# A change to a kernel

A Trainium2 kernel in raw Bass. Each change is traced through the code before it is run; then its result is given, and at the end why.

## The inputs

From the reference program:

~~~python
kernel_name = 'mk_seq_postln_d1_jaxref_r4_6ea101'
~~~

The reference program's inputs, by name, type and shape:

~~~text
L0_attn_u: float32 [1, 4096, 512]
L0_attn_W_in: float32 [512, 2320]
L0_attn_conv_w: float32 [4, 1280]
L0_attn_conv_b: float32 [1280]
L0_attn_dt_bias: float32 [16]
L0_attn_A_log: float32 [16]
L0_attn_D: float32 [16]
L0_attn_norm_scale: float32 [1024]
L0_attn_W_out: float32 [1024, 512]
L0_ffn_W_up: float32 [2048, 512]
L0_ffn_b_up: float32 [2048]
L0_ffn_W_down: float32 [256, 2048]
L0_ffn_b_down: float32 [256]
L0_ffn_W_q: float32 [1024, 256]
L0_ffn_keys: float32 [8, 64, 2, 64]
L0_ffn_down_embed: float32 [4096, 256]
L0_ffn_up_embed: float32 [4096, 512]
~~~

## The kernel

This version passes the check below. Parts that the changes do not touch are left out, as marked.

~~~python
from contextlib import ExitStack
import numpy as np
import concourse.bass as bass
from concourse import mybir
F32 = mybir.dt.float32
U32 = mybir.dt.uint32
ALU = mybir.AluOpType
ACT = mybir.ActivationFunctionType
AX = mybir.AxisListType
P = 128
T = 4096
D = 512
DI = 1024
NS = 128
NH = 16
HD = 64
TAPS = 4
CONV = DI + 2 * NS
DPROJ = 2 * DI + 2 * NS + NH
# ... lines 20 to 26 left out
ROW = DP + D
NT = T // P
KD = D // P
# ... lines 30 to 36 left out
PICKS = EH * TOP
NG = 2 * EH
DTB = 8
EPS = 1e-5
BANK = 512
BUFS = 4
GROUPS = ("DD", "PPPD", "DD", "DDD", "PPD", "DDD", "PD", "DDD", "PDDD", "DDD", "DDD", "PDDD", "PDD", "PPPD", "PP", "PD", "PPPPD", "D", "PDD", "PPPPD", "D", "DD")
# ... lines 44 to 47 left out
KINDS = "".join(GROUPS)
PE_ROWS = [k for k in range(PICKS) if KINDS[k] == "P"]
DVE_ROWS = [k for k in range(PICKS) if KINDS[k] == "D"]
NPR = len(PE_ROWS)
# ... lines 52 to 54 left out
def build(nc, uT, u, W_in, W_out, W_upT, W_downT, W_q, keysT, embed, consts, iota8, conv_w, conv_b,
          dt_bias, A_log, D_cols, norm_cols, b_up, b_down, out):
    with ExitStack() as ctx:
        def sb(name, shape, dt=F32):
            return ctx.enter_context(nc.sbuf_tensor(name, shape, dt))
        def sem(name):
            return ctx.enter_context(nc.semaphore(name))
        w_in = sb("w_in", [P, KD, DPROJ])
        w_out = sb("w_out", [P, KX, D])
# ... lines 64 to 67 left out
        ident, later, upto, ones = (cst[:, n, :] for n in range(4))
# ... lines 69 to 75 left out
        small = sb("small", [P, 3, NH])
        steps = sb("steps", [P, NT, NH])
        epsc = sb("epsc", [P, 1])
        ring = sb("ring", [P, RING, ROW])
        ut = sb("ut", [P, D])
        h = sb("h", [P, DP])
        raw = sb("raw", [P, KC, TAPS - 1 + P])
# ... lines 83 to 89 stand in the diff
        xdt = sb("xdt", [P, DI])
        xdec = sb("xdec", [P, DI])
        state = sb("state", [P, DI])
        x1 = sb("x1", [P, D])
        st6 = sb("st6", [P, 6])
        mv = sb("mv", [P, 2])
        sm = sb("sm", [P, 8])
# ... lines 97 to 104 left out
        hcur = sb("hcur", [P, DP])
        acc = sb("acc", [P, 2, D])
        zp = sb("zp", [P, PICKS])
# ... lines 108 to 117 stand in the diff
        btok, cbm = bcb[:, 0, :], bcb[:, 1, :]
        xskip = raw[:, 0:KX, TAPS - 1:]
        y = xdt
        yT = xdec
        h1T = seg
        u_tok = zs[:, D:DI]
        x1T = zs[:, 0:D].rearrange("p (k c) -> p k c", k=KD)
# ... lines 125 to 131 stand in the diff
        Y_BANKS, ST_BANKS, YT_BANKS, OP, XBC_BANKS = (6, 7), (4, 1), (2, 0), 6, (7, 2, 0)
        X1T, UP_BANKS, DOWN, HT, SIM_BANKS, SUM, BACK = 6, (4, 1, 7, 2), 6, 6, (7, 6), 5, 2
        running = bank[3]
# ... lines 135 to 139 left out
        u_stage = [stage[:, a:a + DTB * D].rearrange("p (t k c) -> p t k c", t=DTB, k=KD) for a in (WQ_END, 0)]
        KEY_BANKS, dt_banks = (0, 1, 2, 4), (3, 5)
        dt_stage = [acc[:, 1, :], x1[:, :]]
        soft_buf = {0: [acc[:, 0, n * P:(n + 1) * P] for n in range(3)],
                    1: [acc[:, 0, 0:3 * P], acc[:, 1, 0:3 * P], scaled[:, 0, 0:3 * P]]}
        soft_tiles = {0: slice(0, DTB), 1: slice(DTB, NT)}
        w_small, wdt_in, wz_in = sem("w_small"), sem("wdt_in"), sem("wz_in")
        w_in_in, w_out_in, w_up_in, w_down_in, wq_in = (
            sem(n) for n in ("w_in_in", "w_out_in", "w_up_in", "w_down_in", "wq_in"))
        ublk_in, ut_in, utok_in = [sem("ublk_in0"), sem("ublk_in1")], sem("ut_in"), sem("utok_in")
        row_in = [sem(f"row_in{n}") for n in range(RING)]
        out_done = sem("out_done")
        zeroed, const_made, expa_made = sem("zeroed"), sem("const_made"), sem("expa_made")
        keyw_mm, keyw_out = sem("keyw_mm"), sem("keyw_out")
        dt_mm, dt_copied, dt_turned, dt_raw, dt_act, dt_dve = (
            sem(n) for n in ("dt_mm", "dt_copied", "dt_turned", "dt_raw", "dt_act", "dt_dve"))
        xbc_mm, z_mm, seg_mm, xT_mm, cb_mm, yoff_mm, y_mm, st_mm = (
            sem(n) for n in ("xbc_mm", "z_mm", "seg_mm", "xT_mm", "cb_mm", "yoff_mm", "y_mm", "st_mm"))
        yT_mm, op_mm, x1T_mm, h1_mm, hp_mm, hT_mm, sim_mm, row_pe, back_mm = (
            sem(n) for n in ("yT_mm", "op_mm", "x1T_mm", "h1_mm", "hp_mm", "hT_mm", "sim_mm", "row_pe", "back_mm"))
        hist_ok, raw_ok, tap_ok, xc_ok, z_ok, am_ok, e_ok, dec_ok = (
# ... lines 161 to 171 stand in the diff
                             "row_used", "sum_ok", "r2_ok", "o_ok"))
        block = ctx.enter_context(nc.Block())
        @block.sync
        def _(sp):
            def load_u_block(b):
                sp.dma_start(u_stage[b % 2], uT[b * DTB:(b + 1) * DTB].rearrange("t p (k c) -> p t k c", k=KD))\
# ... lines 178 to 185 left out
            for b in range(2, NT // DTB):
                sp.wait_ge(dt_mm, 2 * b - 2)
                load_u_block(b)
            sp.wait_ge(y_ok, 2)
            sp.dma_start(u_tok, u[0]).then_inc(utok_in, 16)
            def load_ut(i):
                sp.wait_ge(z_mm, 2 * i)
                sp.dma_start(ut[:, :], uT[bass.ds(i, 1)].rearrange("t p c -> p (t c)")).then_inc(ut_in, 16)
            def load_u(i):
                sp.wait_ge(y_ok, 2 * i + 2)
                sp.dma_start(u_tok, u[bass.ds(i, 1)].rearrange("t p c -> p (t c)")).then_inc(utok_in, 16)
            def store(t):
                sp.wait_ge(o_ok, t + 1)
                sp.dma_start(out[bass.ds(t, 1)].rearrange("t p c -> p (t c)"), obuf).then_inc(out_done, 16)
# ... lines 200 to 202 left out
            for i in range(2, NT - 1):
# ... lines 204 to 206 left out
            load_u(NT - 1)
            store(NT - 3)
            store(NT - 2)
            store(NT - 1)
            sp.wait_ge(out_done, 16 * NT + 16)
        @block.gpsimd
        def _(pool):
            pool.memset(epsc[:, :], EPS).then_inc(zeroed, 1)
            pool.memset(smb[:, :], 0.0).then_inc(out_done, 16)
            pool.memset(state[:, :], 0.0).then_inc(zeroed, 1)
            pool.memset(raw[:, :, 0:TAPS - 1], 0.0).then_inc(zeroed, 1)
            def gathers(t, half, first):
                pool.wait_ge(idx_ok, t + 1)
                for k in range(PICKS):
                    j, of = (k - RING, t) if k >= RING else (max(range(k, PICKS, RING)), t - 1)
                    if k >= RING or not first:
                        if j in PE_ROWS:
                            pool.wait_ge(scaled_ok, NPR * of + PE_ROWS.index(j) + 1)
                        else:
                            pool.wait_ge(row_used, len(DVE_ROWS) * of + DVE_ROWS.index(j) + 1)
                    pool.indirect_dma_start(
                        out=ring[:, k % RING, :], out_offset=None, in_=embed,
                        in_offset=bass.IndirectOffsetOnAxis(ap=idx[:, half, k:k + 1], axis=0))\
                        .then_inc(row_in[k % RING], 16)
            gathers(0, 0, True)
            for j in range(0, (NT - 2) // 2):
                gathers(2 * j + 1, 1, False)
                gathers(2 * j + 2, 0, False)
            gathers(NT - 1, 1, False)
        @block.tensor
        def _(pe):
# ... lines 238 to 246 left out
            def dt_proj(b):
# ... lines 248 to 250 left out
                for half in range(2):
                    for k in range(KD):
                        m = pe.matmul(bank[dt_banks[half]][0:NH, :].rearrange("p (t c) -> p t c", t=DTB // 2),
                                      w_in[:, k, DPROJ - NH:DPROJ],
                                      u_stage[b % 2][:, half * DTB // 2:(half + 1) * DTB // 2, k, :],
                                      start=(k == 0), stop=(k == KD - 1))
                    m.then_inc(dt_mm, 1)
            def turn_dt(b):
                pe.wait_ge(dt_copied, 2 * b + 2)
                for j in range(DTB):
                    at = dt_stage[j // (DTB // 2)]
                    col = j % (DTB // 2) * P
                    m = pe.transpose(bank[dt_banks[0]][:, j * NH:(j + 1) * NH], at[0:NH, col:col + P],
                                     ident[0:NH, 0:NH])
# ... lines 265 to 270 left out
            def xbc_proj(i, first, part):
# ... lines 272 to 275 left out
                elif not first:
                    pe.wait_ge(st_ok, 2 * i - 1 + part)
# ... lines 278 to 282 left out
            def turn_xbc(i, first, part):
                pe.wait_ge(xr_ok, 3 * i + part + 1)
                if not first:
                    if part == 0:
                        pe.wait_ge(y_ok, 2 * i)
                    else:
                        pe.wait_ge(yT_ok, 2 * i)
                    if XBC_BANKS[part] == BACK and i > 2:
                        pe.wait_ge(sum_ok, 3 * i - 8)
                for c in range(4 * part, min(4 * part + 4, KC)):
                    m = pe.transpose(bank[XBC_BANKS[part]][:, (c % 4) * P:(c % 4 + 1) * P], seg[:, c, :], ident)
# ... lines 294 to 301 left out
            def step_sums(i, b):
# ... lines 303 to 305 left out
                pe.matmul(bank[SEG_BANKS[b]][:, :], later, seg[:, 4 * b:4 * b + 4, :],
                          start=True, stop=True).then_inc(seg_mm, 1)
            def turn_x(i):
                pe.wait_ge(xc_ok, i + 1)
                for c in range(KX):
                    if c % 4 == 0:
                        pe.wait_ge(e_ok, 4 * i + 1 + c // 4)
                    m = pe.transpose(bank[XT_BANKS[c // 4]][:, (c % 4) * P:(c % 4 + 1) * P], xc[:, c, :], ident)
                    if c % 4 == 3:
                        m.then_inc(xT_mm, 1)
# ... lines 316 to 324 stand in the diff
                    pe.wait_ge(zeroed, 3)
                else:
                    pe.wait_ge(st_ok, 2 * i)
                pe.wait_ge(e_ok, 4 * i + 4)
                for b in range(2):
                    if b == 1:
                        pe.wait_ge(dec_ok, 4 * i + 4)
                    m = pe.matmul(bank[YOFF_BANKS[b]][:, :], xc[:, KX + 1, :], state[:, b * BANK:(b + 1) * BANK],
                                  start=True, stop=True)
                m.then_inc(yoff_mm, 1)
            def y_diag(i, first, b):
                if b == 0:
# ... lines 337 to 339 left out
                    pe.wait_ge(xdt_ok, 2 * i + 2)
                    pe.wait_ge(g_ok, i + 1)
                at = bank[Y_BANKS[b]]
                for c in range(4 * b, 4 * b + 4):
                    col = (c % 4) * P
                    pe.matmul(at[:, col:col + P], xskip[:, c, :], ident, start=(c % 4 == 0), stop=False,
                              is_transpose=True, skip_group_check=True)
                    for hh in (2 * c, 2 * c + 1):
                        m = pe.matmul(at[:, col + hh % 2 * HD:col + hh % 2 * HD + HD], seg[:, hh, :],
                                      xdt[:, hh * HD:(hh + 1) * HD], start=False,
                                      stop=(c % 4 == 3 and hh % 2 == 1), skip_group_check=True)
                if b == 1:
                    m.then_inc(y_mm, 1)
# ... lines 353 to 359 stand in the diff
                pe.wait_ge(y_ok, 2 * i + 2)
                for c in range(KX):
                    m = pe.transpose(bank[YT_BANKS[c // 4]][:, (c % 4) * P:(c % 4 + 1) * P], y[:, c * P:(c + 1) * P],
                                     ident)
                    if c % 4 == 3:
                        m.then_inc(yT_mm, 1)
            def out_proj(i, first, b):
                if first and b == 0:
                    pe.wait_ge(const_made, KX)
                pe.wait_ge(yT_ok, 2 * i + b + 1)
                for c in range(4 * b, 4 * b + 4):
                    m = pe.matmul(bank[OP][:, :], yT[:, c * P:(c + 1) * P], w_out[:, c, :],
                                  start=(c == 0), stop=(c == KX - 1))
                if b == 1:
                    m.then_inc(op_mm, 1)
# ... lines 375 to 381 stand in the diff
                    if first:
                        pe.wait_ge(w_up_in, 16)
                    pe.wait_ge(x1T_ok, i + 1)
                if b < 2:
                    pe.wait_ge(st_ok, 2 * i + b + 1)
# ... lines 387 to 392 left out
            def turn_up(i, b):
                pe.wait_ge(h1_copied, 4 * i + b + 1)
                for c in range(4):
                    m = pe.transpose(bank[UP_BANKS[b]][:, c * P:(c + 1) * P], h1[:, b % 2, c * P:(c + 1) * P], ident)
                m.then_inc(h1_turned, 1)
            def down_proj(i, b, first, ahead):
# ... lines 399 to 401 left out
                pe.wait_ge(h1_ok, 4 * i + b + 1)
# ... lines 403 to 407 left out
            def turn_h(i, ahead):
                pe.wait_ge(h_ok, i + 1)
                for c in range(KP):
                    m = pe.transpose(bank[HT][:, c * P:(c + 1) * P], h[:, c * P:(c + 1) * P], ident)
                m.then_inc(hT_mm, 1)
            def key_scores(i, b):
                if b == 0:
                    pe.wait_ge(hT_ok, i + 1)
# ... lines 416 to 419 left out
            def weighted(t, g, first):
                for k in rows_of(g, "P"):
                    n = PE_ROWS.index(k)
                    pe.wait_ge(scaled_ok, NPR * t + n + 1)
                    if n == 0 and not first:
                        pe.wait_ge(turned_ok, t)
                    for c in range(KD):
                        m = pe.matmul(bank[SUM][:, c * P:(c + 1) * P], scaled[:, (NPR * t + n) % BUFS, c * P:(c + 1) * P],
                                      ident, start=(n == 0 and c == 0), stop=(n == NPR - 1 and c == KD - 1),
                                      is_transpose=True, skip_group_check=True)
                    m.then_inc(row_pe, 1)
            def turn_back(t):
                pe.wait_ge(turned_ok, t + 1)
                for c in range(KD):
                    m = pe.transpose(bank[BACK][:, c * P:(c + 1) * P], turned[:, c * P:(c + 1) * P], ident)
                m.then_inc(back_mm, 1)
            def tile(i, first, ahead):
                def old(*which):
                    for g in which:
                        if not first:
                            weighted(i - 1, g, False)
                def new(*which):
                    for g in which:
# ... lines 443 to 527 left out
            for i in range(1, NT - 1):
                tile(i, False, True)
            tile(NT - 1, False, False)
            for g in range(NEW, NGRP):
                weighted(NT - 1, g, False)
            turn_back(NT - 1)
        @block.scalar
        def _(act):
            w_in_k = W_in.rearrange("(k p) n -> p k n", p=P)
            act.dma_start(w_in[:, :, DPROJ - NH:DPROJ], w_in_k[:, :, DPROJ - NH:DPROJ]).then_inc(wdt_in, 16)
            act.dma_start(small[:, 0, :], dt_bias).then_inc(w_small, 16)
            act.dma_start(small[:, 1, :], A_log).then_inc(w_small, 16)
# ... lines 540 to 549 left out
            def copy_dt(b):
                for half in range(2):
                    act.wait_ge(dt_mm, 2 * b + half + 1)
                    act.activation(dt_stage[half][0:NH, :], bank[dt_banks[half]][0:NH, :], ACT.Copy).then_inc(dt_copied, 1)
            def soft_parts(n):
                act.wait_ge(dt_raw, 1 if n == 0 else NT // DTB)
                act.activation(soft_buf[n][0].rearrange("p (t c) -> p t c", c=NH), steps[:, soft_tiles[n], :], ACT.Abs)\
                    .then_inc(dt_act, 1)
                act.wait_ge(dt_act, 2 * n + 1)
                act.activation(soft_buf[n][0], soft_buf[n][0], ACT.Exp, scale=-1.0).then_inc(dt_act, 1)
# ... lines 560 to 562 left out
            act.activation(small[:, 2, :], small[:, 1, :], ACT.Exp).then_inc(expa_made, 1)
            soft_parts(0)
            act.wait_ge(zeroed, 3)
            def coefs(t, g):
# ... lines 567 to 569 left out
                for k in range(FIRST[g], FIRST[g + 1]):
                    m = act.activation(coef[:, k:k + 1], prob_v[:, k:k + 1], ACT.Silu, scale=zp[:, k:k + 1])
                m.then_inc(coef_ok, 1)
                mine = rows_of(g, "P")
                if mine:
                    act.wait_ge(coef_ok, NGRP * t + g + 1)
                for k in mine:
# ... lines 577 to 579 left out
                    act.activation(scaled[:, n % BUFS, :], ring[:, k % RING, DP:ROW], ACT.Copy, scale=coef[:, k:k + 1])\
                        .then_inc(scaled_ok, 1)
            def sum_out(t):
# ... lines 583 to 589 stand in the diff
                act.wait_ge(xr_mm, 3 * i + part + 1)
                n = min(4, KC - 4 * part)
                act.activation(seg[:, 4 * part:4 * part + n, :],
                               bank[XR_BANKS[part]][:, 0:n * P].rearrange("p (a c) -> p a c", a=n), ACT.Copy)\
                    .then_inc(xr_ok, 1)
            def inputs(i, b):
# ... lines 596 to 601 left out
                act.activation(raw[:, 4 * b:4 * b + n, TAPS - 1:],
                               at[:, 0:n * P].rearrange("p (a c) -> p a c", a=n), ACT.Copy).then_inc(raw_ok, 1)
                for c in range(4 * b, 4 * b + n):
                    m = act.activation(xc[:, c, :], at[:, (c % 4) * P:(c % 4 + 1) * P], ACT.Identity,
                                       bias=cbias[:, c:c + 1], scale=taps[:, c, TAPS - 1:TAPS])
                m.then_inc(tap_ok, 1)
            def conv_silu(i):
                act.wait_ge(conv_ok, PARTS * 3 * (i + 1))
                act.activation(xc[:, :, :], xc[:, :, :], ACT.Silu).then_inc(xc_ok, 1)
                act.activation(raw[:, :, 0:TAPS - 1], raw[:, :, P:P + TAPS - 1], ACT.Copy).then_inc(hist_ok, 1)
            def skip_term(i):
                act.wait_ge(xc_ok, i + 1)
                act.wait_ge(hist_ok, i + 1)
                for c in range(KX):
# ... lines 616 to 626 stand in the diff
                act.wait_ge(z_mm, 2 * i + b + 1)
                if b == 0 and not first:
                    act.wait_ge(sim_mm, 2 * i)
                act.activation(zs[:, b * BANK:(b + 1) * BANK], bank[Z_BANKS[b]][:, :], ACT.Silu).then_inc(z_ok, 1)
            def decays(i, first):
                for b, at in enumerate(SEG_BANKS):
                    act.wait_ge(seg_mm, 4 * i + b + 1)
# ... lines 634 to 639 stand in the diff
                if not first:
                    act.wait_ge(st_mm, 2 * i)
# ... lines 642 to 661 stand in the diff
                    if b == 0:
                        act.wait_ge(st_mm, 2 * i + 2)
                    act.activation(yT[:, b * BANK:(b + 1) * BANK], bank[YT_BANKS[b]][:, :], ACT.Identity).then_inc(yT_ok, 1)
            def gated_squares(i):
                act.wait_ge(yT_mm, 2 * i + 2)
                act.activation(y[:, :], y[:, :], ACT.Square, accum_out=sm[:, 0:1]).then_inc(sq_ok, 1)
            def gated_rms(i):
# ... lines 669 to 675 stand in the diff
                act.activation(x1T, bank[X1T][:, :].rearrange("p (a c) -> p a c", a=KD), ACT.Copy).then_inc(x1T_ok, 1)
            def up_copy(i, b):
                act.wait_ge(h1_mm, 4 * i + b + 1)
                if 4 * i + b >= 2:
                    act.wait_ge(h1_turned, 4 * i + b - 1)
                act.activation(h1[:, b % 2, :], bank[UP_BANKS[b]][:, :], ACT.Copy).then_inc(h1_copied, 1)
            def up_silu(i, b):
                act.wait_ge(h1_turned, 4 * i + b + 1)
                for c in range(4 * b, 4 * b + 4):
                    m = act.activation(h1T[:, c, :], bank[UP_BANKS[b]][:, (c % 4) * P:(c % 4 + 1) * P], ACT.Silu,
                                       bias=bup[:, c:c + 1])
                m.then_inc(h1_ok, 1)
            def turn_h(i):
                act.wait_ge(hT_mm, i + 1)
                act.activation(hT, bank[HT][:, 0:DP].rearrange("p (a c) -> p a c", a=KP), ACT.Copy).then_inc(hT_ok, 1)
            def soft_exp(i):
                act.wait_ge(soft_ok, 4 * i + 1)
                act.activation(raised[:, :, :], raised[:, :, :], ACT.Exp).then_inc(exp_ok, 1)
            def back_sqrt(t):
                act.wait_ge(sum_ok, 3 * t + 3)
                act.activation(smb[:, 0:1], mvb[:, 1:2], ACT.Sqrt, bias=epsc[:, :]).then_inc(ln2_ok, 1)
            def hand_over(i, first):
                act.wait_ge(h_ok, i + 1)
# ... lines 699 to 709 stand in the diff
                        if not first:
                            coefs(i - 1, g)
                def new(*which):
                    for g in which:
# ... lines 714 to 723 left out
                    inputs(i + 1, 1)
                    inputs(i + 1, 2)
                old(7)
# ... lines 727 to 733 stand in the diff
                old(9)
                up_copy(i, 3)
                up_silu(i, 2)
# ... lines 737 to 740 left out
                if ahead:
                    masked_steps(i + 1, range(0, NH // 4), False)
                    conv_silu(i + 1)
                    masked_steps(i + 1, range(NH // 4, NH // 2), False)
                    masked_steps(i + 1, range(NH // 2, 3 * NH // 4), False)
                old(13)
                if ahead:
                    masked_steps(i + 1, range(3 * NH // 4, NH), False)
# ... lines 749 to 754 left out
                    decays(i + 1, False)
                soft_exp(i)
                old(16)
# ... lines 758 to 777 stand in the diff
                new(1, 2)
                if ahead:
                    gated_rms(i + 1)
                if not first:
                    back_sqrt(i - 1)
# ... lines 783 to 788 stand in the diff
                inputs(0, b)
            masked_steps(0, range(NH), True)
            conv_silu(0)
            gate(0, True, 0)
            gate(0, True, 1)
            act.dma_start(w_up[:, :, :], W_upT.rearrange("(k p) n -> p k n", p=P)).then_inc(w_up_in, 16)
            act.dma_start(w_down[:, :, :], W_downT.rearrange("(k p) n -> p k n", p=P)).then_inc(w_down_in, 16)
# ... lines 796 to 804 stand in the diff
            gated_rms(0)
# ... lines 806 to 811 stand in the diff
            tile(NT - 1, False, False)
            for g in range(NEW, NGRP):
# ... lines 814 to 819 stand in the diff
                dve.wait_ge(keyw_mm, c + 1)
                dve.tensor_copy(w_key[:, c // 2, (c % 2) * BANK:(c % 2 + 1) * BANK], bank[KEY_BANKS[c]][:, :])\
                    .then_inc(keyw_out, 1)
            dve.wait_ge(w_small, 160)
            def raw_dt(b):
                dve.wait_ge(dt_turned, b + 1)
                dve.tensor_tensor(steps[:, b * DTB:(b + 1) * DTB, :],
                                  bank[dt_banks[0]][:, 0:DTB * NH].rearrange("p (t n) -> p t n", n=NH),
                                  small[:, 0:1, :].to_broadcast([P, DTB, NH]), ALU.add).then_inc(dt_raw, 1)
            def softplus(n):
                e, p, r = soft_buf[n]
                x = steps[:, soft_tiles[n], :].rearrange("p a b -> p (a b)")
# ... lines 832 to 837 left out
                dve.tensor_tensor(r, e, r, ALU.mult).then_inc(dt_dve, 1)
                dve.wait_ge(dt_dve, at + 3)
                dve.tensor_tensor(e, r, r, ALU.mult).then_inc(dt_dve, 1)
                dve.wait_ge(dt_dve, at + 4)
                dve.tensor_scalar(p, e, 1.0 / 17, None, ALU.mult).then_inc(dt_dve, 1)
                for m, odd in enumerate((15, 13, 11, 9, 7, 5, 3)):
                    dve.wait_ge(dt_dve, at + 5 + m)
                    dve.scalar_tensor_tensor(out=p, in0=p, scalar=1.0 / odd, in1=e, op0=ALU.add, op1=ALU.mult)\
                        .then_inc(dt_dve, 1)
                dve.wait_ge(dt_dve, at + 12)
                dve.scalar_tensor_tensor(out=p, in0=p, scalar=1.0, in1=r, op0=ALU.add, op1=ALU.mult)\
                    .then_inc(dt_dve, 1)
                dve.tensor_scalar(x, x, 0.0, 0.5, ALU.max, ALU.mult).then_inc(dt_dve, 1)
                dve.wait_ge(dt_dve, at + 14)
                dve.tensor_tensor(p, p, x, ALU.add).then_inc(dt_dve, 1)
# ... lines 853 to 869 stand in the diff
                else:
                    dve.wait_ge(conv_ok, PARTS * (3 * i + j - 1) + part + 1)
                for c in range(4 * part, min(4 * part + 4, KC)):
                    m = dve.scalar_tensor_tensor(out=xc[:, c, :], in0=raw[:, c, j:j + P], scalar=taps[:, c, j:j + 1],
                                                 in1=xc[:, c, :], op0=ALU.mult, op1=ALU.add)
                m.then_inc(conv_ok, 1)
            def scaled_x(i):
# ... lines 877 to 883 stand in the diff
                dve.tensor_tensor(cbm, cbm, upto, ALU.mult).then_inc(cbm_ok, 1)
                dve.wait_ge(e_ok, 4 * i + 4)
# ... lines 886 to 894 stand in the diff
                                  decay[:, 0, 8 * b:8 * b + 8].unsqueeze(2).to_broadcast([P, 8, HD]),
                                  ALU.mult).then_inc(yoff_ok, 1)
            def scan_add(i, b):
                half = slice(b * BANK, (b + 1) * BANK)
                dve.wait_ge(yoff_ok, 2 * i + b + 1)
                dve.tensor_tensor(y[:, half], y[:, half], bank[Y_BANKS[b]][:, :], ALU.add).then_inc(y_half, 1)
            def scan_gate(i, b):
                half = slice(b * BANK, (b + 1) * BANK)
                dve.wait_ge(z_ok, 2 * i + 2)
# ... lines 904 to 910 stand in the diff
                                      bank[ST_BANKS[b]][:, :], ALU.add).then_inc(st_ok, 1)
            def residual(i):
                dve.wait_ge(rms_ok, i + 1)
                dve.reciprocal(sm[:, 2:3], sm[:, 1:2]).then_inc(rr_ok, 1)
# ... lines 915 to 931 stand in the diff
                    dve.wait_ge(hcur_ok, i)
                dve.tensor_tensor(h[:, :], bank[DOWN][:, 0:DP], bdown[:, :], ALU.add).then_inc(h_ok, 1)
            def top_half(i, b):
# ... lines 935 to 938 left out
            def find_half(i, b):
                dve.wait_ge(top1_ok, 2 * i + b + 1)
                for g in range(8 * b, 8 * b + 8):
                    m = dve.max_index(i1[:, g, :], v1[:, g, :], bank[SIM_BANKS[b]][:, (g % 8) * NK:(g % 8 + 1) * NK])
# ... lines 943 to 949 stand in the diff
            def top_pairs(i):
                dve.wait_ge(pair_ok, i + 1)
                for n in range(EH):
                    m = dve.max(out=v2[:, n, :], in_=allsc[:, n, :])
                m.then_inc(top2_ok, 1)
            def shifted(i):
                dve.wait_ge(top2_ok, 4 * i + 1)
                dve.tensor_tensor(raised[:, :, :], v2[:, :, :], v2[:, :, 0:1].to_broadcast([P, EH, TOP]), ALU.subtract)\
# ... lines 958 to 968 left out
            def picked(i):
                dve.wait_ge(found_ok, 2 * i + 2)
                dve.wait_ge(top2_ok, 4 * i + 4)
                for n in range(TOP):
                    dve.scalar_tensor_tensor(out=hot[:, :, :, n], in0=place[:, :, :, :].rearrange("p b n k -> p (b n) k"),
                                             scalar=float(n), in1=i1[:, :, n:n + 1].to_broadcast([P, NG, TOP]),
                                             op0=ALU.is_equal, op1=ALU.mult).then_inc(pick_ok, 1)
            def numbers(i):
# ... lines 977 to 979 left out
                dve.scalar_tensor_tensor(out=idx[:, bass.ds(i % 2, 1), :], in0=ixy[:, 0:1, :], scalar=float(NK), in1=ixy[:, 1:2, :],
                                         op0=ALU.mult, op1=ALU.add).then_inc(idx_ok, 1)
            def softmax(i, first):
                dve.wait_ge(exp_ok, i + 1)
# ... lines 984 to 987 left out
                if not first:
                    dve.wait_ge(coef_ok, NGRP * i)
                dve.tensor_tensor(prob[:, :, :], raised[:, :, :], psm[:, 1, :].unsqueeze(2).to_broadcast([P, EH, TOP]),
                                  ALU.mult).then_inc(soft_ok, 1)
            def uses(k):
                return len(range(k % RING, PICKS, RING))
            def dot(t, k, last):
                dve.wait_ge(row_in[k % RING], 16 * (uses(k) * t + k // RING + 1))
                m = dve.scalar_tensor_tensor(out=ring[:, k % RING, 0:DP], in0=ring[:, k % RING, 0:DP], scalar=1.0,
                                             in1=hcur[:, :], op0=ALU.mult, op1=ALU.mult, accum_out=zp[:, k:k + 1])
                if last:
                    m.then_inc(dot_ok, 1)
# ... lines 1000 to 1006 stand in the diff
                    dve.wait_ge(o_ok, t)
                dve.scalar_tensor_tensor(out=total if n == len(DVE_ROWS) - 1 else running[:, :],
                                         in0=ring[:, k % RING, DP:ROW], scalar=coef[:, k:k + 1],
                                         in1=x1[:, :] if n == 0 else running[:, :],
                                         op0=ALU.mult, op1=ALU.add).then_inc(row_used, 1)
            def weigh_all(t, g, first):
                for n in range(g - LAG + 1, g + 1):
                    mine = rows_of(n, "D")
                    if mine:
                        dve.wait_ge(coef_ok, NGRP * t + n + 1)
                    for k in mine:
                        weigh(t, k, first)
            def group(t, g, first):
                mine = range(FIRST[g], FIRST[g + 1])
                late = rows_of(g - LAG, "D") if g >= LAG else []
                if g == 0:
                    dve.wait_ge(hcur_ok, t + 1)
                    dve.wait_ge(soft_ok, 4 * t + 4)
                for n in range(max(len(mine), len(late))):
                    if n < len(mine):
                        dot(t, mine[n], n == len(mine) - 1)
                    if n < len(late):
                        if n == 0:
                            dve.wait_ge(coef_ok, NGRP * t + g - LAG + 1)
                        weigh(t, late[n], first)
            def back_sum(t):
                dve.wait_ge(row_used, len(DVE_ROWS) * (t + 1))
                dve.wait_ge(back_mm, t + 1)
                dve.tensor_tensor(total, total, bank[BACK][:, :], ALU.add).then_inc(sum_ok, 1)
                dve.wait_ge(sum_ok, 3 * t + 1)
                dve.bn_stats(st6b[:, :], total).then_inc(sum_ok, 1)
                dve.wait_ge(sum_ok, 3 * t + 2)
                dve.bn_aggr(mvb[:, :], st6b[:, :]).then_inc(sum_ok, 1)
# ... lines 1040 to 1049 stand in the diff
                        if not first:
                            group(i - 1, g, False)
                def new(*which):
                    for g in which:
                        group(i, g, first)
                old(4, 5, 6)
                if ahead:
                    convolve(i + 1, 0, 0)
                old(7)
# ... lines 1059 to 1065 stand in the diff
                    convolve(i + 1, 1, 1)
                old(9)
                if ahead:
# ... lines 1069 to 1090 left out
                numbers(i)
                if ahead:
                    scaled_x(i + 1)
# ... lines 1094 to 1099 stand in the diff
                    scan_out(i + 1, 1)
                    scan_add(i + 1, 0)
                    scan_add(i + 1, 1)
# ... lines 1103 to 1114 left out
                if ahead:
                    residual(i + 1)
                if not first:
# ... lines 1118 to 1124 stand in the diff
            dve.wait_ge(w_out_in, 16)
            for c in range(KX):
                dve.tensor_scalar(w_out[:, c, :], w_out[:, c, :], ncol[:, c:c + 1], None, ALU.mult)\
# ... lines 1128 to 1133 stand in the diff
                part(0, 1)
            new_state(0)
            raw_dt(2)
            residual(0)
# ... lines 1138 to 1143 stand in the diff
            tile(NT - 1, False, False)
            for g in range(NEW, NGRP):
                group(NT - 1, g, False)
            weigh_all(NT - 1, NGRP - 1, False)
            back_sum(NT - 1)
            back_norm(NT - 1)
def kernel(L0_attn_u, L0_attn_W_in, L0_attn_conv_w, L0_attn_conv_b, L0_attn_dt_bias, L0_attn_A_log, L0_attn_D,
# ... lines 1151 to 1162 left out
    u = a(L0_attn_u).reshape(NT, P, D)
# ... lines 1164 to 1166 left out
    arrays = {
        "uT": c(u.reshape(NT, P, KD, P).transpose(0, 3, 2, 1).reshape(NT, P, D)),
# ... lines 1169 to 1182 left out
        "D_cols": cols(np.repeat(a(L0_attn_D), HD), KX),
# ... lines 1184 to 1189 left out
    args.append(nc.dram_tensor("out", (NT, P, D), F32, kind="ExternalOutput").ap())
    build(nc, *args)
    r = run_bass_kernel_spmd(nc, [arrays], core_ids=[0])
    return r.results[0]["out"].reshape(1, T, D)
~~~

## The check

Each version is built for the chip and then run in the instruction-level simulator with its race detector on. The run must end, and the outputs must be finite and agree with the reference within bounds. A version can fail by a data race, a semaphore race, a deadlock, NaN or inf, wrong values, a read of memory that it has not written, or a refusal by the build. The simulator fills memory that was never written with NaN and refuses most reads of bytes that still belong to an earlier tile.

## Change 1, to the kernel above

~~~diff
--- before.py
+++ after.py
@@ -83,7 +83,7 @@
         h1 = sb("h1", [P, 2, BANK])
         xc = sb("xc", [P, KC, P])
         zs = sb("zs", [P, DI])
-        cur = sb("cur", [P, 2, NH])
+        decs = sb("decs", [P, NT, NH])
         decay = sb("decay", [P, 3, NH])
         seg = sb("seg", [P, NH, P])
         bcb = sb("bcb", [P, 2, P])
@@ -108,10 +108,9 @@
         raised = sb("raised", [P, EH, TOP])
         coef = sb("coef", [P, PICKS])
         scaled = sb("scaled", [P, BUFS, D])
-        turned = sb("turned", [P, D])
         st6b = sb("st6b", [P, 6])
         mvb = sb("mvb", [P, 2])
-        smb = sb("smb", [P, 2])
+        smb = sb("smb", [P, 3])
         uT_v = ut[:, :].rearrange("p (k c) -> p k c", k=KD)
         prob_v = prob[:, :, :].rearrange("p n k -> p (n k)")
         ixy = v1[:, :, :].rearrange("p (b n) k -> p b (n k)", b=2)
@@ -125,7 +124,8 @@
         hT = zs[:, D + DP:DI].rearrange("p (k c) -> p k c", k=KP)
         allsc = xdt[:, 0:BANK].rearrange("p (n c) -> p n c", n=EH)
         hot = xdt[:, :].rearrange("p (g k a) -> p g k a", g=NG, a=TOP)
-        x1_new = xdt[:, 0:D]
+        turned = h1[:, 0, :]
+        x1_raw = xdt[:, 0:D]
         total, obuf = acc[:, 0, :], acc[:, 1, :]
         bank = [ctx.enter_context(nc.psum_tensor(f"bank{n}", [P, BANK], F32)) for n in range(8)]
         Z_BANKS, SEG_BANKS, XT_BANKS, MISC, YOFF_BANKS = (0, 2), (4, 1, 0, 2), (4, 1), 0, (2, 0)
@@ -161,11 +161,11 @@
             sem(n) for n in ("hist_ok", "raw_ok", "tap_ok", "xc_ok", "z_ok", "am_ok", "e_ok", "dec_ok"))
         xr_mm, xr_ok, skip_ok = sem("xr_mm"), sem("xr_ok"), sem("skip_ok")
         h1_copied, h1_turned = sem("h1_copied"), sem("h1_turned")
-        yT_ok, sq_ok, rms_ok, ln_ok, x1T_ok, h1_ok, hT_ok, exp_ok, hcur_ok, coef_ok, scaled_ok, turned_ok, ln2_ok, saved_ok = (
+        yT_ok, sq_ok, rms_ok, ln_ok, x1T_ok, h1_ok, hT_ok, exp_ok, hcur_ok, coef_ok, scaled_ok, turned_ok, ln2_ok = (
             sem(n) for n in ("yT_ok", "sq_ok", "rms_ok", "ln_ok", "x1T_ok", "h1_ok", "hT_ok", "exp_ok", "hcur_ok",
-                             "coef_ok", "scaled_ok", "turned_ok", "ln2_ok", "saved_ok"))
-        cur_ok, conv_ok, cbm_ok, xdt_ok, g_ok, xdec_ok, yoff_ok, y_half, y_ok, dcy_ok, st_ok, rr_ok, bn_ok, x1_ok, h_ok = (
-            sem(n) for n in ("cur_ok", "conv_ok", "cbm_ok", "xdt_ok", "g_ok", "xdec_ok", "yoff_ok", "y_half", "y_ok",
+                             "coef_ok", "scaled_ok", "turned_ok", "ln2_ok"))
+        decs_ok, conv_ok, cbm_ok, xdt_ok, g_ok, xdec_ok, yoff_ok, y_half, y_ok, dcy_ok, st_ok, rr_ok, bn_ok, x1_ok, h_ok = (
+            sem(n) for n in ("decs_ok", "conv_ok", "cbm_ok", "xdt_ok", "g_ok", "xdec_ok", "yoff_ok", "y_half", "y_ok",
                              "dcy_ok", "st_ok", "rr_ok", "bn_ok", "x1_ok", "h_ok"))
         top1_ok, found_ok, pair_ok, top2_ok, pick_ok, ixy_ok, idx_ok, soft_ok, dot_ok, row_used, sum_ok, r2_ok, o_ok = (
             sem(n) for n in ("top1_ok", "found_ok", "pair_ok", "top2_ok", "pick_ok", "ixy_ok", "idx_ok", "soft_ok", "dot_ok",
@@ -316,9 +316,9 @@
                 pe.wait_ge(e_ok, 4 * i + 3)
                 pe.transpose(bank[MISC][:, 0:P], xc[:, KX, :], ident)
                 pe.matmul(bank[MISC][:, P:2 * P], xc[:, KX, :], xc[:, KX + 1, :], start=True, stop=True)
-                pe.matmul(bank[MISC][:, 2 * P:2 * P + NH], upto, cur[:, 1, :], start=True, stop=True)
-                pe.matmul(bank[MISC][:, 2 * P + NH:2 * P + 2 * NH], later, cur[:, 1, :], start=True, stop=True)
-                pe.matmul(bank[MISC][:, 3 * P:3 * P + NH], ones, cur[:, 1, :], start=True, stop=True)\
+                pe.matmul(bank[MISC][:, 2 * P:2 * P + NH], upto, decs[:, i, :], start=True, stop=True)
+                pe.matmul(bank[MISC][:, 2 * P + NH:2 * P + 2 * NH], later, decs[:, i, :], start=True, stop=True)
+                pe.matmul(bank[MISC][:, 3 * P:3 * P + NH], ones, decs[:, i, :], start=True, stop=True)\
                     .then_inc(cb_mm, 1)
             def y_off(i, first):
                 if first:
@@ -353,7 +353,7 @@
             def state_in(i):
                 pe.wait_ge(dec_ok, 4 * i + 4)
                 for b in range(2):
-                    pe.wait_ge(xdec_ok, 2 * i + b + 1)
+                    pe.wait_ge(xdec_ok, i + 1)
                     pe.matmul(bank[ST_BANKS[b]][:, :], btok, xdec[:, b * BANK:(b + 1) * BANK],
                               start=True, stop=True).then_inc(st_mm, 1)
             def turn_y(i):
@@ -375,7 +375,7 @@
             def turn_x1(i):
                 pe.wait_ge(x1_ok, i + 1)
                 for k in range(KD):
-                    m = pe.transpose(bank[X1T][:, k * P:(k + 1) * P], x1_new[:, k * P:(k + 1) * P], ident)
+                    m = pe.transpose(bank[X1T][:, k * P:(k + 1) * P], x1[:, k * P:(k + 1) * P], ident)
                 m.then_inc(x1T_mm, 1)
             def up_proj(i, b, first, ahead):
                 if b == 0:
@@ -583,7 +583,7 @@
                 act.wait_ge(row_pe, NPR * (t + 1))
                 if t > 0:
                     act.wait_ge(back_mm, t)
-                act.activation(turned[:, :], bank[SUM][:, :], ACT.Copy).then_inc(turned_ok, 1)
+                act.activation(turned, bank[SUM][:, :], ACT.Copy).then_inc(turned_ok, 1)
             def xbc_copy(i, part):
                 if part == 0 and i > 0:
                     act.wait_ge(y_mm, i)
@@ -616,11 +616,11 @@
                     m = act.activation(xskip[:, c, :], xc[:, c, :], ACT.Copy, scale=dcol[:, c:c + 1])
                 m.then_inc(skip_ok, 1)
             def masked_steps(i, which, first):
-                act.wait_ge(cur_ok, 2 * i + 2)
+                act.wait_ge(decs_ok, 1 if i < DTB else 2)
                 if not first:
                     act.wait_ge(hp_mm, i)
                 for hh in which:
-                    m = act.activation(seg[:, hh, :], upto, ACT.Copy, scale=cur[:, 1, hh:hh + 1])
+                    m = act.activation(seg[:, hh, :], upto, ACT.Copy, scale=decs[:, i, hh:hh + 1])
                     if hh % 4 == 3:
                         m.then_inc(am_ok, 1)
             def gate(i, first, b):
@@ -634,6 +634,10 @@
                     act.activation(seg[:, 4 * b:4 * b + 4, :],
                                    bank[at][:, :].rearrange("p (a c) -> p a c", a=4), ACT.Exp).then_inc(e_ok, 1)
                 act.wait_ge(cb_mm, i + 1)
+                if not first:
+                    act.wait_ge(xdec_ok, i)
+                if not first:
+                    act.wait_ge(dcy_ok, i)
                 act.activation(decay[:, 0, :], bank[MISC][:, 2 * P:2 * P + NH], ACT.Exp).then_inc(dec_ok, 1)
                 act.activation(decay[:, 1, :], bank[MISC][:, 3 * P:3 * P + NH], ACT.Exp).then_inc(dec_ok, 1)
                 act.activation(decay[:, 2, :], bank[MISC][:, 2 * P + NH:2 * P + 2 * NH], ACT.Exp).then_inc(dec_ok, 1)
@@ -642,20 +646,6 @@
                     act.wait_ge(g_ok, i)
                 act.activation(bcb[:, :, :], bank[MISC][:, 0:2 * P].rearrange("p (a c) -> p a c", a=2), ACT.Copy)\
                     .then_inc(dec_ok, 1)
-            def end_decay(i, which):
-                act.wait_ge(xdt_ok, 2 * i + 2)
-                act.wait_ge(dec_ok, 4 * i + 3)
-                for hh in which:
-                    m = act.activation(xdec[:, hh * HD:(hh + 1) * HD], xdt[:, hh * HD:(hh + 1) * HD], ACT.Copy,
-                                       scale=decay[:, 2, hh:hh + 1])
-                m.then_inc(xdec_ok, 1)
-            def state_decay(i, which):
-                act.wait_ge(yoff_mm, i + 1)
-                act.wait_ge(dec_ok, 4 * i + 2)
-                for hh in which:
-                    m = act.activation(state[:, hh * HD:(hh + 1) * HD], state[:, hh * HD:(hh + 1) * HD], ACT.Copy,
-                                       scale=decay[:, 1, hh:hh + 1])
-                m.then_inc(dcy_ok, 1)
             def turn_y(i):
                 for b in range(2):
                     act.wait_ge(yT_mm, 2 * i + b + 1)
@@ -669,7 +659,7 @@
                 act.wait_ge(sq_ok, i + 1)
                 act.activation(sm[:, 1:2], sm[:, 0:1], ACT.Sqrt, scale=1.0 / DI, bias=epsc[:, :]).then_inc(rms_ok, 1)
             def deviation(i):
-                act.wait_ge(bn_ok, 4 * i + 3)
+                act.wait_ge(bn_ok, 5 * i + 3)
                 act.activation(sm[:, 3:4], mv[:, 1:2], ACT.Sqrt, bias=epsc[:, :]).then_inc(ln_ok, 1)
             def turn_x1(i):
                 act.wait_ge(x1T_mm, i + 1)
@@ -699,11 +689,15 @@
                 if not first:
                     act.wait_ge(dot_ok, NGRP * i)
                 act.activation(hcur[:, :], h[:, :], ACT.Copy).then_inc(hcur_ok, 1)
-            def save_x1(i, first):
-                act.wait_ge(x1_ok, i + 1)
-                if not first:
-                    act.wait_ge(row_used, len(DVE_ROWS) * i - len(DVE_ROWS) + 1)
-                act.activation(x1[:, :], x1_new, ACT.Copy).then_inc(saved_ok, 1)
+            def x1_norm(i):
+                act.wait_ge(bn_ok, 5 * i + 5)
+                if i > 0:
+                    act.wait_ge(row_used, len(DVE_ROWS) * (i - 1) + 1)
+                act.activation(x1[:, :], x1_raw, ACT.Identity, bias=sm[:, 5:6], scale=sm[:, 4:5]).then_inc(x1_ok, 1)
+            def out_norm(t):
+                act.wait_ge(r2_ok, 2 * t + 2)
+                act.wait_ge(out_done, 16 * t + 16)
+                act.activation(obuf, total, ACT.Identity, bias=smb[:, 2:3], scale=smb[:, 1:2]).then_inc(o_ok, 1)
             def tile(i, first, ahead):
                 def old(*which):
                     for g in which:
@@ -727,7 +721,8 @@
                 up_copy(i, 0)
                 old(8)
                 up_silu(i, 0)
-                save_x1(i, first)
+                if not first:
+                    out_norm(i - 1)
                 up_copy(i, 1)
                 up_silu(i, 1)
                 up_copy(i, 2)
@@ -758,20 +753,13 @@
                 if ahead:
                     skip_term(i + 1)
                 old(17)
-                if ahead:
-                    end_decay(i + 1, range(NH // 2))
                 old(18)
-                if ahead:
-                    end_decay(i + 1, range(NH // 2, NH))
                 old(19)
-                if ahead:
-                    state_decay(i + 1, range(NH // 2))
                 old(20, 21)
                 hand_over(i, first)
                 if ahead:
                     turn_y(i + 1)
                     gated_squares(i + 1)
-                    state_decay(i + 1, range(NH // 2, NH))
                 new(0)
                 if not first:
                     sum_out(i - 1)
@@ -783,6 +771,7 @@
                 new(3)
                 if ahead:
                     deviation(i + 1)
+                    x1_norm(i + 1)
             for b in range(3):
                 xbc_copy(0, b)
             for b in range(3):
@@ -796,9 +785,6 @@
             decays(0, True)
             skip_term(0)
             copy_dt(1)
-            for half in (range(NH // 2), range(NH // 2, NH)):
-                end_decay(0, half)
-                state_decay(0, half)
             copy_dt(2)
             turn_y(0)
             gated_squares(0)
@@ -806,6 +792,7 @@
             deviation(0)
             copy_dt(3)
             soft_parts(1)
+            x1_norm(0)
             tile(0, True, True)
             for i in range(1, NT - 1):
                 tile(i, False, True)
@@ -814,6 +801,7 @@
                 coefs(NT - 1, g)
             sum_out(NT - 1)
             back_sqrt(NT - 1)
+            out_norm(NT - 1)
         @block.vector
         def _(dve):
             for c in range(2 * KP):
@@ -853,17 +841,19 @@
                 dve.wait_ge(dt_dve, at + 15)
                 dve.tensor_scalar(x, p, 2.0, None, ALU.mult).then_inc(dt_dve, 1)
                 dve.wait_ge(dt_dve, at + 16)
+            def step_decays(n):
+                tiles = slice(0, DTB) if n == 0 else slice(DTB, NT)
+                count = DTB if n == 0 else NT - DTB
+                dve.scalar_tensor_tensor(out=decs[:, tiles, :], in0=steps[:, tiles, :], scalar=-1.0,
+                                         in1=small[:, 2:3, :].to_broadcast([P, count, NH]),
+                                         op0=ALU.mult, op1=ALU.mult).then_inc(decs_ok, 1)
             raw_dt(0)
             softplus(0)
             dve.wait_ge(expa_made, 1)
+            step_decays(0)
             dve.wait_ge(zeroed, 3)
             def heads(ap):
                 return ap.rearrange("p (n c) -> p n c", c=HD)
-            def time_steps(i):
-                dt_i = steps[:, bass.ds(i, 1), :]
-                dve.tensor_scalar(cur[:, 0:1, :], dt_i, 1.0, None, ALU.mult).then_inc(cur_ok, 1)
-                dve.scalar_tensor_tensor(out=cur[:, 1:2, :], in0=dt_i, scalar=-1.0, in1=small[:, 2:3, :],
-                                         op0=ALU.mult, op1=ALU.mult).then_inc(cur_ok, 1)
             def convolve(i, j, part):
                 if j == 0:
                     dve.wait_ge(tap_ok, PARTS * i + part + 1)
@@ -877,7 +867,7 @@
                 for b in range(2):
                     dve.wait_ge(xT_mm, 2 * i + b + 1)
                     dve.tensor_tensor(heads(xdt[:, b * BANK:(b + 1) * BANK]), heads(bank[XT_BANKS[b]][:, :]),
-                                      cur[:, 0, 8 * b:8 * b + 8].unsqueeze(2).to_broadcast([P, 8, HD]),
+                                      steps[:, i, 8 * b:8 * b + 8].unsqueeze(2).to_broadcast([P, 8, HD]),
                                       ALU.mult).then_inc(xdt_ok, 1)
             def masked_products(i):
                 dve.wait_ge(dec_ok, 4 * i + 4)
@@ -886,9 +876,14 @@
                 dve.wait_ge(cbm_ok, i + 1)
                 dve.tensor_tensor(seg[:, :, :], seg[:, :, :], cbm.unsqueeze(1).to_broadcast([P, NH, P]),
                                   ALU.mult).then_inc(g_ok, 1)
+            def end_decay(i):
+                dve.wait_ge(xdt_ok, 2 * i + 2)
+                dve.wait_ge(dec_ok, 4 * i + 3)
+                dve.tensor_tensor(heads(xdec[:, :]), heads(xdt[:, :]), decay[:, 2, :].unsqueeze(2).to_broadcast([P, NH, HD]),
+                                  ALU.mult).then_inc(xdec_ok, 1)
             def scan_out(i, b):
                 dve.wait_ge(yoff_mm, i + 1)
-                dve.wait_ge(xdec_ok, 2 * i + 2)
+                dve.wait_ge(xdec_ok, i + 1)
                 dve.wait_ge(y_mm, i + 1)
                 half = slice(b * BANK, (b + 1) * BANK)
                 dve.tensor_tensor(heads(y[:, half]), heads(bank[YOFF_BANKS[b]][:, :]),
@@ -904,7 +899,11 @@
                 dve.wait_ge(y_half, 2 * i + b + 1)
                 dve.tensor_tensor(y[:, half], y[:, half], zs[:, half], ALU.mult).then_inc(y_ok, 1)
             def new_state(i):
-                dve.wait_ge(dcy_ok, 2 * i + 2)
+                dve.wait_ge(yoff_mm, i + 1)
+                dve.wait_ge(dec_ok, 4 * i + 2)
+                dve.tensor_tensor(heads(state[:, :]), heads(state[:, :]), decay[:, 1, :].unsqueeze(2).to_broadcast([P, NH, HD]),
+                                  ALU.mult).then_inc(dcy_ok, 1)
+                dve.wait_ge(dcy_ok, i + 1)
                 for b in range(2):
                     dve.wait_ge(st_mm, 2 * i + b + 1)
                     dve.tensor_tensor(state[:, b * BANK:(b + 1) * BANK], state[:, b * BANK:(b + 1) * BANK],
@@ -915,17 +914,18 @@
                 dve.wait_ge(rr_ok, i + 1)
                 dve.wait_ge(op_mm, i + 1)
                 dve.wait_ge(utok_in, 16 * i + 16)
-                dve.scalar_tensor_tensor(out=x1_new, in0=bank[OP][:, :], scalar=sm[:, 2:3], in1=u_tok,
+                dve.scalar_tensor_tensor(out=x1_raw, in0=bank[OP][:, :], scalar=sm[:, 2:3], in1=u_tok,
                                          op0=ALU.mult, op1=ALU.add).then_inc(bn_ok, 1)
-                dve.wait_ge(bn_ok, 4 * i + 1)
-                dve.bn_stats(st6[:, :], x1_new).then_inc(bn_ok, 1)
-                dve.wait_ge(bn_ok, 4 * i + 2)
+                dve.wait_ge(bn_ok, 5 * i + 1)
+                dve.bn_stats(st6[:, :], x1_raw).then_inc(bn_ok, 1)
+                dve.wait_ge(bn_ok, 5 * i + 2)
                 dve.bn_aggr(mv[:, :], st6[:, :]).then_inc(bn_ok, 1)
             def norm1(i):
                 dve.wait_ge(ln_ok, i + 1)
                 dve.reciprocal(sm[:, 4:5], sm[:, 3:4]).then_inc(bn_ok, 1)
-                dve.wait_ge(bn_ok, 4 * i + 4)
-                dve.tensor_scalar(x1_new, x1_new, mv[:, 0:1], sm[:, 4:5], ALU.subtract, ALU.mult).then_inc(x1_ok, 1)
+                dve.wait_ge(bn_ok, 5 * i + 4)
+                dve.scalar_tensor_tensor(out=sm[:, 5:6], in0=mv[:, 0:1], scalar=-1.0, in1=sm[:, 4:5], op0=ALU.mult, op1=ALU.mult)\
+                    .then_inc(bn_ok, 1)
             def private(i, first):
                 dve.wait_ge(hp_mm, i + 1)
                 if not first:
@@ -943,7 +943,7 @@
                 m.then_inc(found_ok, 1)
             def pair_sums(i):
                 dve.wait_ge(top1_ok, 2 * i + 2)
-                dve.wait_ge(saved_ok, i + 1)
+                dve.wait_ge(x1_ok, i + 1)
                 dve.tensor_tensor(allsc.rearrange("p n (a b) -> p n a b", a=TOP),
                                   v1[:, 0:EH, :].unsqueeze(3).to_broadcast([P, EH, TOP, TOP]),
                                   v1[:, EH:NG, :].unsqueeze(2).to_broadcast([P, EH, TOP, TOP]), ALU.add).then_inc(pair_ok, 1)
@@ -1000,7 +1000,7 @@
             def weigh(t, k, first):
                 n = DVE_ROWS.index(k)
                 if n == 0:
-                    dve.wait_ge(saved_ok, t + 1)
+                    dve.wait_ge(x1_ok, t + 1)
                 if n > 0 or not first:
                     dve.wait_ge(row_used, len(DVE_ROWS) * t + n)
                 if n == len(DVE_ROWS) - 1 and not first:
@@ -1040,10 +1040,9 @@
             def back_norm(t):
                 dve.wait_ge(ln2_ok, t + 1)
                 dve.reciprocal(smb[:, 1:2], smb[:, 0:1]).then_inc(r2_ok, 1)
-                dve.wait_ge(r2_ok, t + 1)
-                dve.wait_ge(out_done, 16 * t + 16)
-                dve.tensor_scalar(obuf, total, mvb[:, 0:1], smb[:, 1:2], ALU.subtract, ALU.mult)\
-                    .then_inc(o_ok, 1)
+                dve.wait_ge(r2_ok, 2 * t + 1)
+                dve.scalar_tensor_tensor(out=smb[:, 2:3], in0=mvb[:, 0:1], scalar=-1.0, in1=smb[:, 1:2], op0=ALU.mult, op1=ALU.mult)\
+                    .then_inc(r2_ok, 1)
             def tile(i, first, ahead):
                 def old(*which):
                     for g in which:
@@ -1059,7 +1058,6 @@
                 if ahead:
                     convolve(i + 1, 0, 1)
                     convolve(i + 1, 0, 2)
-                    time_steps(i + 1)
                 old(8)
                 if ahead:
                     convolve(i + 1, 1, 0)
@@ -1094,6 +1092,7 @@
                 old(18)
                 if ahead:
                     masked_products(i + 1)
+                    end_decay(i + 1)
                 old(19, 20, 21)
                 if ahead:
                     scan_out(i + 1, 0)
@@ -1118,7 +1117,6 @@
                     back_norm(i - 1)
                 if ahead:
                     norm1(i + 1)
-            time_steps(0)
             for j in range(TAPS - 1):
                 for part in range(PARTS):
                     convolve(0, j, part)
@@ -1128,6 +1126,7 @@
                     .then_inc(const_made, 1)
             scaled_x(0)
             masked_products(0)
+            end_decay(0)
             raw_dt(1)
             for part in (scan_out, scan_add, scan_gate):
                 part(0, 0)
@@ -1138,6 +1137,7 @@
             norm1(0)
             raw_dt(3)
             softplus(1)
+            step_decays(1)
             tile(0, True, True)
             for i in range(1, NT - 1):
                 tile(i, False, True)
~~~

### Trace

1. Hunks in order.
   - Buffers: `cur` becomes `decs` [P, NT, NH]; `turned` becomes `h1[:, 0, :]`; `smb` gains a column; `x1_new` is renamed `x1_raw`, still `xdt[:, 0:D]`.
   - Semaphores: `saved_ok` goes and `cur_ok` becomes `decs_ok`.
   - PE: the MISC sums read `decs[:, i, :]`; `state_in` waits `xdec_ok, i + 1`; `turn_x1` reads `x1`.
   - ACT: `sum_out` writes the alias; `masked_steps` reads `decs`; `decays` gains waits on `xdec_ok` and `dcy_ok`; `end_decay` and `state_decay` leave; `bn_ok` counts by 5; `save_x1` leaves; `x1_norm` and `out_norm` arrive, with calls in `tile` and the prologue/epilogue.
   - DVE: `step_decays` replaces `time_steps`; `scaled_x` reads `steps`; `end_decay` and the state decay move here; `norm1` and `back_norm` write negated mean times reciprocal; waits on `saved_ok` become `x1_ok`.

2. Who fills `decs` before its first read? `step_decays(0)` follows `softplus(0)`, whose last line waits `dt_dve, at + 16`, and `expa_made` covers `small[:, 2, :]`. It writes tiles 0..7 and makes `decs_ok` 1. `step_decays(1)` writes 8..31 and makes it 2. `masked_steps` waits 1 for i = 0 and 7, and 2 for i = 8 and 31. PE reads after `e_ok, 4 * i + 3`, an increment made by ACT after its `decs_ok` wait. Each tile is written once, so no later overwrite exists.

3. Does DVE `end_decay` overwrite `xdec` while PE still reads it as `yT`? For tile i+1, DVE has already passed `residual(i)` with `dve.wait_ge(op_mm, i + 1)`, which is posted after the last `out_proj(i)` matmul. The new `xdec` is read after `xdec_ok, i + 1`, and ACT writes `yT` only after `st_mm, 2 * i + 2`. `scan_out` overwrites `xdt` only after `xdec_ok, i + 1`. These all close.

4. State decay: `new_state` waits `yoff_mm, i + 1` before scaling `state`, then waits its own `dcy_ok, i + 1` before adding. That own-engine wait is needed, since the Trainium skill's VectorE page says the DRAIN does not make a same-engine read-after-write safe. The decay slices are rewritten by `decays(i)` after `xdec_ok, i` and `dcy_ok, i`: for i = 1 both want 1, supplied by tile 0. Nothing opens there.

5. First normalisation counts: `residual` makes three `bn_ok` increments and `norm1` two. For tile 0 the values run 1, 2, 3, 4, 5; `deviation` waits 3, `norm1` waits 4, `x1_norm` waits 5. For tile 31 the last value is 160 = 5·31+5. `x1_norm` reads `x1_raw`, and `pair_sums`, which overwrites that region, waits `x1_ok, i + 1`. Operands are [P, 1] bias and scale on a ScalarE activation, which the Trainium skill's ScalarE page allows.

6. `x1` is also `dt_stage[1]`. Does `x1_norm(0)` overwrite it before PE turns block 3? `soft_parts(1)` comes first on ACT and waits `dt_raw, NT // DTB`, which is 4; `raw_dt(3)` waits `dt_turned, 4`. Ordered.

7. In steady state `x1_norm(i + 1)` at the end of ACT tile i waits `row_used, len(DVE_ROWS) * i + 1`. The first weighing of tile i occurs in `group(i, LAG)`. `LAG` is among omitted lines, so whether this falls within tile i on DVE or at `old(4, 5, 6)` cannot be read. No conclusion rests on it.

8. `turned` on `h1[:, 0, :]`: `sum_out(i-1)` comes after `up_silu(i, 2)`, which waited `h1_turned, 4 * i + 3`, so PE's read of the earlier contents is over. The next `up_copy(i + 1, 0)` comes after `back_sqrt(i - 1)` on ACT, which waits `sum_ok`, and `back_sum(i-1)` had waited `back_mm, i`. The alias is covered both ways.

9. Now `out_norm`. Its first line is `act.wait_ge(r2_ok, 2 * t + 2)`. In ACT `tile` the order is `up_copy(i, 0)`, `old(8)`, `up_silu(i, 0)`, `if not first: out_norm(i - 1)`, `up_copy(i, 1)`, and later `old(9)`, `old(13)`, `sum_out(i - 1)`, `new(1, 2)`, `back_sqrt(i - 1)`. Can `r2_ok` reach the value while ACT stands there?
   - Tile 0 skips the call, being `first`.
   - Tile 1 calls `out_norm(0)`, which needs `r2_ok` >= 2.
   - The increments to `r2_ok` are the two in `back_norm`. `back_norm(0)`, called in DVE tile 1, starts with `dve.wait_ge(ln2_ok, t + 1)`, i.e. 1.
   - `ln2_ok` is incremented by `back_sqrt(0)`, which ACT reaches only later in its tile 1.
   So ACT waits for DVE, and DVE for an instruction behind ACT's own wait.

10. Could the missing lines break that ring? `back_sqrt(0)` waits `sum_ok, 3`, from `back_sum(0)`, which needs `row_used` = `len(DVE_ROWS)` and `back_mm` 1. The last rows of tile 0 belong to groups up to 21, and their coefficients come from ACT's `old(9)` through `old(20, 21)`, also after the blocked call. `back_mm` 1 needs `turned_ok` 1, from `sum_out(0)`, later on ACT too. Three dependencies cross the same point. Even an earlier square root could not have a complete `total` to work from.

11. Does the removed `save_x1` show why its slot was harmless? It waited `x1_ok, i + 1` and the first weighing of tile i-1, both available at that point. `out_norm(i - 1)` instead needs the completed sum of tile i-1, whose work is spread through the rest of tile i. In the epilogue `out_norm(NT - 1)` follows `back_sqrt(NT - 1)` and would be satisfiable; only the call in `tile` is circular.

12. Remaining counts are consistent: `out_norm(t)` waits `out_done` 16t+16, where the Pool memset supplies the initial 16, and `weigh` waits `o_ok, t`. Space: `decs` adds 32·16·4 = 2048 bytes less 128 for `cur`, `smb` adds 4, and `turned` releases 2048, so the total falls.

13. Weighing: steps 2 to 8 yield no race before tile 1. Step 9 is met on every schedule, in the first non-first tile. The forecast is a standstill with ACT at `r2_ok` >= 2, while DVE, PE and the stores wait for ACT.

Verdict before the run: it deadlocks (chance of passing: 2 in 100).

### Result

The version deadlocked.

~~~text
DeadlockException: Deadlock detected!
simulate(): machine quiescent with 40 timeline(s) still parked — deadlock:
  core 0 I-19358: parked on SemWait { wait: SyncWait { sync_type: semaphore, id: 206, ant_name: Some("r2_ok"), wait_mode: sem_ge_imm, wait_value: Some(2), wait_reg: None }, receive_overhead_ns: 4 }
  core 0 I-28953: parked on SemWait { wait: SyncWait { sync_type: semaphore, id: 176, ant_name: Some("coef_ok"), wait_mode: sem_ge_imm, wait_value: Some(10), wait_reg: None }, receive_overhead_ns: 11 }
  core 0 I-406: parked on SemWait { wait: SyncWait { sync_type: semaphore, id: 204, ant_name: Some("row_used"), wait_mode: sem_ge_imm, wait_value: Some(20), wait_reg: None }, receive_overhead_ns: 8 }
  core 0 I-72: parked on SemWait { wait: SyncWait { sync_type: semaphore, id: 188, ant_name: Some("y_ok"), wait_mode: sem_ge_imm, wait_value: Some(6), wait_reg: None }, receive_overhead_ns: 0 }
  core 0 I-8996: parked on SemWait { wait: SyncWait { sync_type: semaphore, id: 165, ant_name: Some("h1_copied"), wait_mode: sem_ge_imm, wait_value: Some(6), wait_reg: None }, receive_overhead_ns: 29 }
[cut]
~~~

## Trying a fix

Step 9 found it: the first parked line is ACT in `out_norm(0)`, wanting `r2_ok` 2 while `back_sqrt(0)` lies behind it. The `coef_ok` 10 and `h1_copied` 6 lines wait on the same ACT queue. The list is cut. `out_norm(i - 1)` must follow `back_sqrt(i - 1)`.

~~~diff
--- before.py
+++ after.py
@@ -722,6 +722,4 @@
                 old(8)
                 up_silu(i, 0)
-                if not first:
-                    out_norm(i - 1)
                 up_copy(i, 1)
                 up_silu(i, 1)
@@ -773,4 +771,6 @@
                     deviation(i + 1)
                     x1_norm(i + 1)
+                if not first:
+                    out_norm(i - 1)
             for b in range(3):
                 xbc_copy(0, b)
~~~

At the end of ACT's tile, `back_sqrt(i - 1)` is already issued, and `back_norm(i - 1)` precedes `norm1(i + 1)` on DVE, so `r2_ok` can arrive. `o_ok` still guards `total`, and `out_done` guards `obuf`. The risks are the hidden position of `store` on SP and a steady-state fault that the early stop concealed, such as the `row_used` wait in `x1_norm`. The `row_used` wait likely holds, since tile 1's `x1_norm` was passed. No space changes. Chance of passing: 87 in 100.

The patched version passed the check.

The pass confirms that `r2_ok`, `out_done` and the `row_used` wait of `x1_norm` are all met on every tile in the simulator; the patched version was not run on a chip. The patch cures the fault and keeps the normalisation on ACT. It gives up the slot between `up_silu(i, 0)` and `up_copy(i, 1)`, so ACT's next tile now queues behind the `r2_ok` and `out_done` waits. What the forecast said of `store` rested on left-out lines.

## Why change 1 failed

The rule comes from the code: one engine's stream may not wait for an increment that depends on a later instruction of that stream. Before the change, DVE did this work in `back_norm`, where the only wait on ACT's arithmetic, `ln2_ok`, had its `back_sqrt` free to run. A chip would hang too (not run): the Trainium skill's hang page names unsatisfiable waits, and its PSUM page calls ScalarE's queue strict FIFO.

The trace in hindsight. The forecast was right. Step 9 decided it, by listing ACT's order, and step 10 showed that coefficients, `turned_ok` and `sum_ok` cross the same point. Step 7 left a doubt because `LAG` is in omitted lines. The failing run settles the first case: ACT reached `out_norm(0)` in tile 1, so `x1_norm(1)` at the end of tile 0 had met `row_used` 1. The patched version's pass settles the remaining tiles for the simulator. The other closed risks, the `turned` alias and the `decs` writes, also stand in the patched version.

To carry over. When an operation moves to another engine's stream, or to another place in its own, check that every increment its waits need can be made without any instruction placed later in that stream, starting with the first tile that issues the call.
